# A change to a kernel

A Trainium2 kernel in raw Bass. Each change is traced through the code before it is run; then its result is given, and at the end why.

## The inputs

From the reference program:

~~~python
kernel_name = 'mk_seq_preln_d1_jaxref_r8_daf3a8'
~~~

The reference program's inputs, by name, type and shape:

~~~text
L0_attn_x: float32 [1, 2048, 256]
L0_attn_global_tokens: float32 [1, 16, 256]
L0_attn_ln_scale: float32 [256]
L0_attn_ln_bias: float32 [256]
L0_attn_Wq: float32 [256, 256]
L0_attn_Wk: float32 [256, 256]
L0_attn_Wv: float32 [256, 256]
L0_attn_Wo: float32 [256, 256]
L0_ffn_gate_w: float32 [64, 256]
L0_ffn_w_gate: float32 [64, 176, 256]
L0_ffn_w_up: float32 [64, 176, 256]
L0_ffn_w_down: float32 [64, 256, 176]
L0_ffn_sh_gate: float32 [352, 256]
L0_ffn_sh_up: float32 [352, 256]
L0_ffn_sh_down: float32 [256, 352]
~~~

## The kernel

This version passes the check below. Parts that the changes do not touch are left out, as marked.

~~~python
from contextlib import ExitStack
import concourse.bass as bass
from concourse import mybir
F32 = mybir.dt.float32
BF16 = mybir.dt.bfloat16
I32 = mybir.dt.int32
U32 = mybir.dt.uint32
ALU = mybir.AluOpType
ACT = mybir.ActivationFunctionType
AX = mybir.AxisListType
P = 128
T, D = 2048, 256
NT = T // P
DC = D // P
H, HD, G, WIN = 16, 16, 16, 32
BLK = 64
NB = P // BLK
WK = WIN + BLK
NK = WK + G
RG = 4
NJ = H // RG
HV = HD + 1
EX, TOPK, F, FS = 64, 6, 176, 352
CAP = 2 * ((T * TOPK + EX - 1) // EX)
MAIN = 256
TPE = CAP // P
FT = F - P
W1C = 2 * P + 64 + FT
# ... lines 29 to 35 stand in the diff
BIG = 1 << 15
# ... lines 37 to 42 stand in the diff
        self.off, self.i, self.coef = off, i, coef
    def __add__(self, n):
        return Step(self.off + n, self.i, self.coef)
    def __sub__(self, n):
        return self + -n
    def times(self, per, n=0):
        const = per * self.off + n
        return const if self.i is None else self.i * (per * self.coef) + const
    def turn(self, per, n=0, ring=UN):
        const = per * (self.off // ring) + n
        return const if self.i is None else self.i * (per * self.coef // ring) + const
    @property
    def slot(self):
        return self.off % UN
    @property
    def odd(self):
        return self.off % 2
    def first(self, n=1):
        return self.i is None and self.off < n
def build(nc, x, glob, ln_s, ln_b, wq, wk, wv, wo, gate, w1, w2, shg, shu, shd, out):
    rows = nc.dram_tensor("expert_rows", (EX * CAP, ROW), F32, kind="Internal").ap()
    acc_a = nc.dram_tensor("acc_a", (T + CAP, D), F32, kind="Internal").ap()
    acc_b = nc.dram_tensor("acc_b", (T + CAP, D), F32, kind="Internal").ap()
    with ExitStack() as ctx:
        def sb(name, shape, dt=F32):
            return ctx.enter_context(nc.sbuf_tensor(name, shape, dt))
        def sem(name):
            return ctx.enter_context(nc.semaphore(name))
        def sem2(name, n=2):
            return [sem(f"{name}{j}") for j in range(n)]
        PS = ctx.enter_context(nc.psum_tensor("PS", [P, 8, 512], F32))
        passed = sem("passed")
        def hold(e, sm, value):
            e.wait_ge(sm, value)
            if not isinstance(value, int):
                e.sem_inc(passed, 1)
# ... lines 79 to 85 stand in the diff
        spare1 = sb("spare1", [P, TPE])
        lns = sb("lns", [P, 2, DC])
        gT = sb("gT", [P, DC, G])
        wq_s, wk_s, wv_s, wo_s = (sb(n, [P, DC, D]) for n in ("wq_s", "wk_s", "wv_s", "wo_s"))
        gate_s = sb("gate_s", [P, DC, EX])
# ... lines 91 to 113 stand in the diff
        VS = sb("VS", [P, 2, H, HV])
        VW = sb("VW", [P, UN, NB, H, HV])
        SM = sb("SM", [P, 2, H, NK])
        smax = sb("smax", [P, 2, H])
        PT = sb("PT", [P, RG, NJ, P])
# ... lines 119 to 121 left out
        X1 = sb("X1", [P, NT, D])
        XR = sb("XR", [P, UN, ROW])
# ... lines 124 to 127 left out
        etop = sb("etop", [P, TOPK])
# ... lines 129 to 133 left out
        hot = sb("hot", [P, 2, TOPK, EX], BF16)
        half = sb("half", [P, TOPK // 2, EX], BF16)
# ... lines 136 to 144 stand in the diff
        TH = sb("TH", [P, FC, P])
        SG1 = sb("SG1", [P, FC, P])
        SH = sb("SH", [P, FC, P])
        W1 = sb("W1", [P, UN, DC, W1C])
        W2 = sb("W2", [P, UN, 2, D])
        XG = sb("XG", [P, UN, 2, ROW])
# ... lines 151 to 154 left out
        dest = sb("dest", [P, UN, 2], I32)
        SL = sb("SL", [P, 2, 2, MAIN])
# ... lines 157 to 174 stand in the diff
        vw_loaded = sem2("vw_loaded", UN)
        s_done, s_read = sem("s_done"), sem("s_read")
        max_ready, exp_ready = sem("max_ready"), sem("exp_ready")
        pt_done, pt_evac, pv_done = sem("pt_done"), sem("pt_evac"), sem("pv_done")
        ao_ready, x2_ready = sem("ao_ready"), sem("x2_ready")
        var_ready, rstd_ready = sem("var_ready"), sem("rstd_ready")
# ... lines 181 to 189 stand in the diff
        routed = sem("routed")
        g_done, u_done = sem("g_done"), sem("u_done")
        tanh_ready, sg_ready = sem("tanh_ready"), sem("sg_ready")
        sh_mul, shd_done, sh_add = sem("sh_mul"), sem("shd_done"), sem("sh_add")
        a_ready, b_ready = sem("a_ready"), sem("b_ready")
        ew_loaded = sem2("ew_loaded", UN)
        idx_ready = sem("idx_ready")
        xg_loaded = sem2("xg_loaded", UN)
# ... lines 198 to 205 left out
        S_ps = PS[:, 0:4, 0:NJ * NK].rearrange("p g (j k) -> p g j k", j=NJ)
        SM_v = SM[:, :, :, :].rearrange("p t (g j) k -> p t g j k", g=RG)
# ... lines 208 to 214 left out
        cnt_ps = PS[:, 5, D + 2 * EX:D + 3 * EX]
        down_ps = PS[:, 6, 0:D]
        V_ps = PS[:, 6, 0:D]
        WO_ps = PS[:, 6, D:2 * D]
# ... lines 219 to 222 left out
        LB, LP, LC, LD, LE, LF = 1, 2, 3, 4, 5, 6
# ... lines 224 to 230 left out
        def in_flight(engine, step):
            for j in range(UN):
                step(Step(j))
            with engine.Fori(0, EX // UN - 2) as i:
                for j in range(UN):
                    step(Step(UN + j, i, UN))
            for j in range(UN):
                step(Step(EX - UN + j))
# ... lines 239 to 260 stand in the diff
                sp.dma_start(W2[0:FT, j, 1, :], w2[bass.ds(e, 1), P:F].rearrange("e p n -> p (e n)")).then_inc(ew_loaded[j], 16)
            slots = rows.rearrange("(e t p) r -> e p t r", t=TPE, p=P)
# ... lines 263 to 274 stand in the diff
                    sp.wait_ge(v_evac, a + 1)
                    if a >= UN:
                        sp.wait_ge(pv_done, RG * (a - UN + 1))
                    v = a % UN
                    sp.dma_start(VW[WIN:WK, v, 0], VS[0:BLK, a % 2]).then_inc(vw_loaded[v], 16)
# ... lines 280 to 289 stand in the diff
                if e2 > 0 and e2 % n == 0:
                    shared_out(e2 // n - 1)
            def shared_out(g):
                n = SG // P
                sp.wait_ge(sh_add, n * (g + 1))
                sp.dma_start(acc_b[g * SG:(g + 1) * SG, :].rearrange("(t p) d -> p t d", p=P),
                             X1[:, g * n:(g + 1) * n, :]).then_inc(b_ready, 16)
            steps(step)
            n0 = MAIN // P
            sp.wait_ge(routed, 1)
# ... lines 300 to 311 left out
            with sp.If(most > MAIN):
# ... lines 313 to 318 left out
                sp.wait_ge(ew_loaded[0], 48)
            with sp.Else():
                sp.wait_ge(ew_loaded[0], 48)
            sp.wait_ge(y_stored[1], 16 * n0 * EX // UN)
            sp.wait_ge(y_stored[3], 16 * n0 * (EX // UN - 1))
            sp.dma_start(out.rearrange("(q r) d -> q (r d)", q=P), acc_b[0:T, :].rearrange("(q r) d -> q (r d)", q=P))\
              .then_inc(out_stored, 16)
# ... lines 326 to 333 stand in the diff
                              start=(d == 0), stop=(d == DC - 1))
            for d in range(DC):
# ... lines 336 to 342 stand in the diff
                    pe.wait_ge(qk_evac, b1 + 1)
                    if b1 > 0:
                        pe.wait_ge(s_read, RG * b1)
                    if b1 > 1:
                        pe.wait_ge(pt_evac, RG * (b1 - 1))
# ... lines 348 to 356 left out
                if live(d1):
# ... lines 358 to 361 left out
                    if d1 > 1:
                        pe.wait_ge(pos_read, d1 - 1)
# ... lines 364 to 366 left out
                if live(e2):
                    pe.wait_ge(sh_mul, e2 + 1)
                    for f in range(FC):
                        mm = pe.matmul(down_ps, SH[:, f, :], shd_s[:, f, :], start=(f == 0), stop=(f == FC - 1))
                    mm.then_inc(shd_done, 1)
                if live(e1):
# ... lines 373 to 378 stand in the diff
                                           start=(k == 0), stop=(k == DC - 1))
                    mm.then_inc(g_done, 1)
                if live(c):
                    pe.wait_ge(ao_ready, c + 1)
                    for k in range(DC):
                        mm = pe.transpose(AOT_ps[:, k, :], AO[:, c % 2, k * P:(k + 1) * P], ident[:, :])
# ... lines 385 to 391 stand in the diff
                        mm = pe.transpose(XT_ps[:, k, :], XN[:, a % 2, k * P:(k + 1) * P], ident[:, :])
                if live(a) or live(c):
                    mm.then_inc(tr_done, 1)
                def transposes(n):
                    pe.wait_ge(exp_ready, RG * b2 + n + 1)
                    if live(b1):
                        pe.wait_ge(s_read, RG * b1 + n + 1)
# ... lines 399 to 406 left out
                if live(a) or live(c):
                    if a > 0:
                        pe.wait_ge(v_evac, min(a, NT))
                    if c > 0:
                        pe.wait_ge(x1_ready, c)
                    if live(e2):
# ... lines 413 to 422 stand in the diff
                    mm.then_inc(vo_done, 1)
                if live(d1):
# ... lines 425 to 427 left out
                if live(d2):
                    pe.wait_ge(m_ready, d2 + 1)
                    if d2 > 0:
                        pe.wait_ge(macc_ready, d2)
                    if not live(d1):
                        pe.wait_ge(gexp_ready, NT)
                        pe.wait_ge(topi_ready, NT)
                        pe.wait_ge(pos_read, d2)
# ... lines 436 to 440 left out
                    transposes(2)
                    transposes(3)
# ... lines 443 to 448 stand in the diff
                        for k in range(DC):
                            for m in range(DC):
# ... lines 451 to 453 left out
                if live(e1):
                    pe.wait_ge(v_evac, min(a + 1, NT))
                    pe.wait_ge(x1_ready, min(c + 1, NT))
# ... lines 457 to 463 left out
                if live(b2):
# ... lines 465 to 468 left out
                    for n in range(RG):
                        pe.wait_ge(pt_evac, RG * b2 + n + 1)
                        for k in range(DC):
                            for e in range(2):
                                h = 8 * k + 2 * n + e
                                for q in range(NB):
                                    mm = pe.matmul(O_ps[q * BLK:(q + 1) * BLK, h, :],
# ... lines 476 to 482 stand in the diff
            pe.matmul(cnt_ps, ones[:, :], Macc[:, :], start=True, stop=True).then_inc(cnt_done, 1)
            pe.wait_ge(cmax_ready, 1)
            pe.wait_ge(sh_add, NT)
            most = pe.value_load(cmax[0:1, 0:1], min_val=0, max_val=T)
            def experts(base, nt):
                n = nt * P
                def rows_t(e):
                    pe.wait_ge(xg_loaded[e.slot], e.turn(16, 16 + base * 16 // UN))
# ... lines 491 to 534 left out
            with pe.If(most > MAIN):
                experts(EX, TPE - MAIN // P)
                pe.wait_ge(cmax_ready, 1)
            with pe.Else():
# ... lines 539 to 555 stand in the diff
                for k in range(NB):
                    if t < 2:
# ... lines 558 to 568 stand in the diff
                    h = NJ * g + k
                    i = act.activation(SM[:, b % 2, h], SM[:, b % 2, h], ACT.Exp, bias=smax[:, b % 2, h:h + 1])
                i.then_inc(exp_ready, 1)
            def pt_copies(b, first):
                for n in (first, first + 1):
# ... lines 574 to 576 left out
                    act.copy(PT[0:NK, n], PT_ps[:, n]).then_inc(pt_evac, 1)
            def step(s):
                a, b1, b2, c, d1, d2, e1 = (s - k for k in (0, LB, LP, LC, LD, LE, LE))
# ... lines 580 to 584 left out
                if live(e1):
                    act.wait_ge(g_done, e1 + 1)
                    if e1 > 0:
                        act.wait_ge(sg_ready, e1)
                    act.activation(TH[:, :, :], g_ps, ACT.Tanh, scale=0.5).then_inc(tanh_ready, 1)
                if live(c):
                    act.wait_ge(tr_done, c + LC + 1)
                    if c >= 2:
                        act.wait_ge(vo_done, c + LC - 1)
                    act.copy(AOT[:, c % 2], AOT_ps).then_inc(aot_evac, 1)
                if live(a):
                    act.wait_ge(tr_done, a + 1)
# ... lines 597 to 602 stand in the diff
                    i.then_inc(xt_evac, 1)
                if live(b2):
                    pt_copies(b2, 0)
                if live(b1):
# ... lines 607 to 626 left out
                if live(a):
# ... lines 628 to 638 left out
                    act.copy(KW[:, a % 2, :, 1, 0:WK], K_ps[:, :, BLK - WIN:P]).then_inc(qk_evac, 1)
                if live(b1):
                    exps(b1, 1)
                    exps(b1, 2)
# ... lines 643 to 650 stand in the diff
            def experts(base, nt):
                n = nt * P
# ... lines 653 to 675 left out
            with act.If(most > MAIN):
                experts(EX, TPE - MAIN // P)
                act.wait_ge(cmax_ready, 1)
            with act.Else():
# ... lines 680 to 701 stand in the diff
                def __call__(self, ins, held=False):
                    self.n += 1
                    ins.then_inc(self.sem, 1)
                    value = self.s.times(self.per, self.base + self.n)
                    if held:
                        hold(dve, self.sem, value)
                    else:
# ... lines 709 to 748 stand in the diff
            def link(ins):
                linked[0] += 1
                ins.then_inc(dve_l, 1)
                dve.wait_ge(dve_l, linked[0])
            def signal(ins, sm, value):
                ins.then_inc(sm, 1)
                dve.wait_ge(sm, value)
# ... lines 756 to 773 stand in the diff
                        if k == 0 and b1 >= 2:
                            dve.wait_ge(exp_ready, RG * (b1 - 1))
                        h = slice(8 * k, 8 * k + 8)
                        dve.tensor_reduce(smax[:, b1 % 2, h], SM[:, b1 % 2, h, :], AX.X, ALU.max, negate=True)\
                           .then_inc(max_ready, 1)
                if live(e1):
                    dve.wait_ge(tanh_ready, e1 + 1)
                    if e1 > 0:
                        dve.wait_ge(sh_mul, e1)
                    dve.scalar_tensor_tensor(out=SG1[:, :, :], in0=TH[:, :, :], scalar=1.0, in1=g_ps,
# ... lines 784 to 802 stand in the diff
                    idx = XR[:, d1 % UN, META:META + TOPK]
# ... lines 804 to 806 left out
                    link(dve.max(top[:, :], gate_ps))
# ... lines 808 to 823 stand in the diff
                    if c >= UN:
                        dve.wait_ge(slot_stored[c % UN], 96 * (c // UN))
                    dve.tensor_scalar(XR[:, c % UN, 0:D], X1[:, c, :], mv3[:, 0:1], rstd3[:, 0:1],
                                      ALU.subtract, ALU.mult).then_inc(x2_ready, 1)
# ... lines 828 to 834 left out
                if live(e1):
                    dve.wait_ge(sg_ready, e1 + 1)
                    dve.wait_ge(u_done, e1 + 1)
                    if e1 > 0:
                        dve.wait_ge(shd_done, e1)
                    dve.scalar_tensor_tensor(out=SH[:, :, :], in0=SG1[:, :, :], scalar=0.5, in1=u_ps,
                                             op0=ALU.mult, op1=ALU.mult).then_inc(sh_mul, 1)
                if live(b2):
                    dve.wait_ge(pv_done, RG * (b2 + 1))
                    if b2 >= 2:
                        dve.wait_ge(tr_done, b2 - 2 + LC + 1)
                    link(dve.reciprocal(rden[:, :], O_ps[:, :, HD]))
                    dve.tensor_tensor(AO[:, b2 % 2, :].rearrange("p (h v) -> p h v", h=H), O_ps[:, :, 0:HD],
# ... lines 848 to 855 stand in the diff
            def experts(base, nt, first):
                n = nt * P
                def choices(e):
                    j = e.slot
                    link = Chain(dve_e, e, NE, base * NE)
# ... lines 861 to 863 left out
                    idx, wts = (XG[:, j, 0:nt, META + k * TOPK:META + (k + 1) * TOPK] for k in range(2))
# ... lines 865 to 909 left out
        def _(pool):
            count = [0]
            def link(ins):
# ... lines 913 to 969 stand in the diff
                    pool.wait_ge(m_ready, d2 + 1)
# ... lines 971 to 988 stand in the diff
                        pool.indirect_dma_start(rows, bass.IndirectOffsetOnAxis(ap=slot[:, d2 % UN, k:k + 1], axis=0),
                                                XR[:, d2 % UN, :], None, bounds_check=EX * CAP - 1,
                                                oob_is_err=False).then_inc(slot_stored[d2 % UN], 16)
            steps(step)
            for t in range(UN):
                pool.wait_ge(slot_stored[t], 96 * NT // UN)
# ... lines 995 to 1066 left out
~~~

## The check

Each version is built for the chip and then run in the instruction-level simulator with its race detector on. The run must end, and the outputs must be finite and agree with the reference within bounds. A version can fail by a data race, a semaphore race, a deadlock, NaN or inf, wrong values, a read of memory that it has not written, or a refusal by the build. The simulator fills memory that was never written with NaN and refuses most reads of bytes that still belong to an earlier tile.

## Change 1, to the kernel above

~~~diff
--- before.py
+++ after.py
@@ -29,7 +29,7 @@
 META = D
 ROW = 272
 ZW = 2176
-ZN = EX * CAP * ROW // (P * ZW)
+ZN = EX * P * ROW // (P * ZW)
 LN_EPS = 1e-5
 SM_SCALE = float(HD) ** -0.5
 NEG = -1e30
@@ -37,6 +37,7 @@
 UN = 4
 SG = 512
 FC = 3
+NQ = NT // 4
 FSP = FC * P
 class Step:
     def __init__(self, off, i=None, coef=0):
@@ -79,7 +80,7 @@
         ident = sb("ident", [P, P])
         tri = sb("tri", [P, P], BF16)
         ones = sb("ones", [P, P], BF16)
-        mask = sb("mask", [P, 2, NB, NK])
+        mask = sb("mask", [P, NB, NK])
         parity = sb("parity", [P, 2])
         iota_e = sb("iota_e", [P, EX])
         token1 = sb("token1", [P, NT])
@@ -91,23 +92,22 @@
         shg_s = sb("shg_s", [P, DC, FSP])
         shu_s = sb("shu_s", [P, DC, FSP])
         shd_s = sb("shd_s", [P, 3, D])
-        XA = sb("XA", [P, NT, D])
         XN = sb("XN", [P, 2, D])
         stats = sb("stats", [P, NT, 6])
         mv1 = sb("mv1", [P, NT, 2])
-        mv2 = sb("mv2", [P, NT, 2])
-        rstd1 = sb("rstd1", [P, NT])
-        rstd2 = sb("rstd2", [P, NT])
-        nmean2 = sb("nmean2", [P, NT])
-        nv = sb("nv", [P, NT])
-        ni = sb("ni", [P, NT], I32)
-        ny = sb("ny", [P, NT])
-        nt_ = sb("nt_", [P, NT])
+        vt1 = sb("vt1", [P, NT])
+        rt1 = sb("rt1", [P, NT])
+        rt2 = sb("rt2", [P, NT])
+        neg1 = sb("neg1", [P, NT])
+        scale1 = sb("scale1", [P, NT])
+        shift1 = sb("shift1", [P, NT])
+        res_scale = sb("res_scale", [P, NT])
+        res_shift = sb("res_shift", [P, NT])
         stats3 = sb("stats3", [P, 6])
         mv3 = sb("mv3", [P, 2])
         rstd3 = sb("rstd3", [P, 1])
         veps = sb("veps", [P, 1])
-        power = sb("power", [P, 1])
+        power = sb("power", [P, NT])
         xnT = sb("xnT", [P, 2, DC, P])
         QT = sb("QT", [P, 2, DC, NB, 2, BLK])
         KW = sb("KW", [P, 2, DC, NB, NK])
@@ -136,9 +136,9 @@
         hotp = sb("hotp", [P, TOPK, EX])
         M = sb("M", [P, 2, EX], BF16)
         Macc = sb("Macc", [P, EX], BF16)
-        place = sb("place", [P, 2, TOPK])
+        place = sb("place", [P, TOPK])
         over = sb("over", [P, TOPK])
-        slotf = sb("slotf", [P, 2, TOPK])
+        slotf = sb("slotf", [P, TOPK])
         slot = sb("slot", [P, UN, TOPK], I32)
         cmaxf = sb("cmaxf", [P, 1])
         cmax = sb("cmax", [P, 1], I32)
@@ -157,18 +157,19 @@
         HE = sb("HE", [P, 2, 2, MAIN])
         YE = sb("YE", [P, UN, 2, D])
         zero = sb("zero", [P, ZW])
-        w_loaded = sem("w_loaded")
+        gkv_loaded, wq_loaded = sem("gkv_loaded"), sem("wq_loaded")
+        ln_loaded, wog_loaded = sem("ln_loaded"), sem("wog_loaded")
+        w2_clear = sem("w2_clear")
+        ident_ready, mask_ready = sem("ident_ready"), sem("mask_ready")
         sh_loaded = sem("sh_loaded")
         init_done = sem("init_done")
         dconst = sem("dconst")
-        zero_ready, rows_zeroed = sem("zero_ready"), sem("rows_zeroed")
+        zero_ready, tile_zeroed, tiles_zeroed = sem("zero_ready"), sem("tile_zeroed"), sem("tiles_zeroed")
         glob_done, glob_evac = sem("glob_done"), sem("glob_evac")
         x_loaded = sem2("x_loaded", 4)
-        dve_0 = sem("dve_0")
-        dve_l, pool_l = sem("dve_l"), sem("pool_l")
+        dve_l = sem("dve_l")
         norm_ready = sem("norm_ready")
-        stat1, stat2 = sem("stat1"), sem("stat2")
-        xa_ready, xn_ready, res_ready = sem("xa_ready"), sem("xn_ready"), sem("res_ready")
+        stat1, var1_ready, xn_ready = sem("stat1"), sem("var1_ready"), sem("xn_ready")
         tr_done, xt_evac, aot_evac = sem("tr_done"), sem("xt_evac"), sem("aot_evac")
         qk_done, qk_evac = sem("qk_done"), sem("qk_evac")
         vo_done, v_evac, x1_ready = sem("vo_done"), sem("v_evac"), sem("x1_ready")
@@ -181,9 +182,9 @@
         x2t_done, x2t_evac = sem("x2t_done"), sem("x2t_evac")
         gp_done = sem("gp_done")
         gmax_ready, gexp_ready, topi_ready = sem("gmax_ready"), sem("gexp_ready"), sem("topi_ready")
-        choice_ready, hot_ready, wts_ready = sem("choice_ready"), sem("hot_ready"), sem("wts_ready")
+        choice_ready, wts_ready = sem("choice_ready"), sem("wts_ready")
         m_ready, macc_ready = sem("m_ready"), sem("macc_ready")
-        pos_read, pos_ready = sem("pos_read"), sem("pos_ready")
+        pos_read = sem("pos_read")
         token_ready = sem("token_ready")
         slot_ready, slot_stored = sem("slot_ready"), sem2("slot_stored", UN)
         cnt_done, cmax_ready = sem("cnt_done"), sem("cmax_ready")
@@ -239,22 +240,27 @@
         def has(e):
             return e.i is not None or 0 <= e.off < EX
         TAIL = (4, 7)
-        NW = 8
         NE = 3
         ctx.enter_context(nc.allow_low_precision(reason="whole numbers up to 16"))
         block = ctx.enter_context(nc.Block())
+        def zero_piece(engine, t, k):
+            dst = rows.rearrange("(e t p) r -> t e (p r)", t=TPE, p=P)[t].rearrange("e (h w) -> e h w", h=2)
+            return engine.dma_start(dst[:, :, k * ZW:(k + 1) * ZW], zero[:, :])
         @block.sync
         def _(sp):
+            sp.dma_start(lns[:, 0, :], ln_s).then_inc(ln_loaded, 16)
             for q in range(4):
                 n = NT // 4
                 sp.dma_start(X1[:, q * n:(q + 1) * n, :], x[q * n * P:(q + 1) * n * P, :].rearrange("(t p) d -> p t d", p=P))\
                   .then_inc(x_loaded[q], 16)
+            sp.dma_start(lns[:, 1, :], ln_b).then_inc(ln_loaded, 16)
             chunk = "(c p) n -> p c n"
-            sp.dma_start(lns[:, 0, :], ln_s).then_inc(w_loaded, 16)
-            sp.dma_start(lns[:, 1, :], ln_b).then_inc(w_loaded, 16)
-            for dst, src in ((wq_s, wq), (wk_s, wk), (wv_s, wv), (gT, glob), (wo_s, wo), (gate_s, gate)):
-                sp.dma_start(dst[:, :, :], src.rearrange(chunk, p=P)).then_inc(w_loaded, 16)
+            for dst, src in ((wo_s, wo), (gate_s, gate)):
+                sp.dma_start(dst[:, :, :], src.rearrange(chunk, p=P)).then_inc(wog_loaded, 16)
             sp.dma_start(shg_s[:, :, 0:FS], shg.rearrange(chunk, p=P)).then_inc(sh_loaded, 16)
+            sp.dma_start(shu_s[:, :, 0:FS], shu.rearrange(chunk, p=P)).then_inc(sh_loaded, 16)
+            sp.dma_start(shd_s[:, 0:2, :], shd[0:2 * P, :].rearrange(chunk, p=P)).then_inc(sh_loaded, 16)
+            sp.dma_start(shd_s[0:FS - 2 * P, 2, :], shd[2 * P:FS, :]).then_inc(sh_loaded, 16)
             def weights(e, j):
                 sp.dma_start(W1[:, j], w1[bass.ds(e, 1)].rearrange("e p c n -> p (e c) n")).then_inc(ew_loaded[j], 16)
                 sp.dma_start(W2[:, j, 0, :], w2[bass.ds(e, 1), 0:P].rearrange("e p n -> p (e n)")).then_inc(ew_loaded[j], 16)
@@ -263,12 +269,6 @@
             def expert_rows(e, j, first, nt):
                 sp.dma_start(XG[:, j, 0:nt, :], slots[bass.ds(e, 1), :, first:first + nt, :].rearrange("e p t r -> p (e t) r"))\
                   .then_inc(xg_loaded[j], 16)
-            pieces = rows.rearrange("(p n) r -> p (n r)", p=P)
-            def zeros(first, n):
-                for k in range(first, first + n):
-                    sp.dma_start(pieces[:, k * ZW:(k + 1) * ZW], zero[:, :]).then_inc(rows_zeroed, 16)
-            sp.wait_ge(zero_ready, 1)
-            zeros(0, ZN // 2)
             def step(s):
                 a, e2 = s, s - LF
                 if live(a):
@@ -280,10 +280,15 @@
                     sp.dma_start(VW[0:WK, v, 1], VS[BLK - WIN:P, a % 2]).then_inc(vw_loaded[v], 16)
                     if a > 0:
                         sp.dma_start(VW[0:WIN, v, 0], VS[P - WIN:P, 1 - a % 2]).then_inc(vw_loaded[v], 16)
-                if s < 2:
-                    zeros(ZN // 2 + s * (ZN // 4), ZN // 4)
-                if s == 2:
-                    sp.wait_ge(dconst, 1)
+                if s == LC:
+                    na = (T + CAP) // P * D // 4
+                    sp.wait_ge(zero_ready, 1)
+                    sp.dma_start(acc_a.rearrange("(p n) d -> p (n d)", p=P).rearrange("p (n w) -> p n w", w=na),
+                                 zero[:, 0:na].unsqueeze(1).broadcast_to([P, 4, na])).then_inc(a_ready, 16)
+                    sp.dma_start(acc_b[T:T + CAP, :].rearrange("(p n) d -> p (n d)", p=P), zero[:, 0:CAP // P * D])\
+                      .then_inc(b_ready, 16)
+                if s == LF + 2:
+                    sp.wait_ge(w2_clear, 1)
                     for j in range(UN):
                         weights(j, j)
                 n = SG // P
@@ -326,8 +331,7 @@
             sp.wait_ge(out_stored, 16)
         @block.tensor
         def _(pe):
-            pe.wait_ge(w_loaded, 16 * NW)
-            pe.wait_ge(init_done, 1)
+            pe.wait_ge(gkv_loaded, 16 * 3)
             for c in range(DC):
                 for d in range(DC):
                     pe.matmul(PS[:, 6, c * G:(c + 1) * G], wk_s[:, d, c * P:(c + 1) * P], gT[:, d, :],
@@ -336,7 +340,6 @@
                 mm = pe.matmul(PS[WK:NK, 7, 0:D], gT[:, d, :], wv_s[:, d, :], start=(d == 0), stop=(d == DC - 1),
                                tile_position=(0, WK))
             mm.then_inc(glob_done, 1)
-            pe.wait_ge(dconst, 2)
             def step(s):
                 a, b1, b2, c, d1, d2, e1, e2 = (s - k for k in (0, LB, LP, LC, LD, LE, LE, LF))
                 if live(b1):
@@ -373,6 +376,8 @@
                     pe.wait_ge(qk_evac, min(a, NT))
                     if e1 > 0:
                         pe.wait_ge(sg_ready, e1)
+                    if e1 == 0:
+                        pe.wait_ge(sh_loaded, 16 * 4)
                     for f in range(FC):
                         for k in range(DC):
                             mm = pe.matmul(g_ps[:, f, :], shg_s[:, k, f * P:(f + 1) * P], X2T[:, e1 % 2, k, :],
@@ -385,7 +390,7 @@
                 if live(a):
                     pe.wait_ge(xn_ready, a + 1)
                     if a == 0:
-                        pe.wait_ge(glob_evac, 1)
+                        pe.wait_ge(ident_ready, 1)
                     else:
                         pe.wait_ge(xt_evac, a)
                     for k in range(DC):
@@ -413,10 +418,14 @@
                         pe.wait_ge(sh_add, e2 + 1)
                 if live(a):
                     pe.wait_ge(xt_evac, a + 1)
+                    if a == 0:
+                        pe.wait_ge(glob_evac, 1)
                     for m in range(DC):
                         mm = pe.matmul(V_ps, xnT[:, a % 2, m, :], wv_s[:, m, :], start=(m == 0), stop=(m == DC - 1))
                 if live(c):
                     pe.wait_ge(aot_evac, c + 1)
+                    if c == 0:
+                        pe.wait_ge(wog_loaded, 16 * 2)
                     for k in range(DC):
                         mm = pe.matmul(WO_ps, AOT[:, c % 2, k, :], wo_s[:, k, :], start=(k == 0), stop=(k == DC - 1))
                 if live(a) or live(c):
@@ -443,6 +452,8 @@
                 if live(a):
                     if a > 0:
                         pe.wait_ge(qk_evac, a)
+                    else:
+                        pe.wait_ge(wq_loaded, 16)
                     if live(e1):
                         pe.wait_ge(sg_ready, e1 + 1)
                     for ps, w in ((Q_ps, wq_s), (K_ps, wk_s)):
@@ -476,7 +487,6 @@
                                                    PT[0:NK, n, NB * k + q, e * BLK:(e + 1) * BLK],
                                                    VW[0:NK, b2 % UN, q, h, :], start=True, stop=True)
                         mm.then_inc(pv_done, 1)
-            pe.wait_ge(sh_loaded, 16 * 4)
             steps(step)
             pe.wait_ge(macc_ready, NT)
             pe.wait_ge(pos_read, NT)
@@ -539,17 +549,24 @@
                 pe.wait_ge(cmax_ready, 1)
         @block.scalar
         def _(act):
-            act.dma_start(shu_s[:, :, 0:FS], shu.rearrange("(c p) n -> p c n", p=P)).then_inc(sh_loaded, 16)
-            act.dma_start(shd_s[:, 0:2, :], shd[0:2 * P, :].rearrange("(c p) n -> p c n", p=P)).then_inc(sh_loaded, 16)
-            act.dma_start(shd_s[0:FS - 2 * P, 2, :], shd[2 * P:FS, :]).then_inc(sh_loaded, 16)
+            chunk = "(c p) n -> p c n"
+            for dst, src in ((gT, glob), (wk_s, wk), (wv_s, wv)):
+                act.dma_start(dst[:, :, :], src.rearrange(chunk, p=P)).then_inc(gkv_loaded, 16)
+            act.dma_start(wq_s[:, :, :], wq.rearrange(chunk, p=P)).then_inc(wq_loaded, 16)
+            act.wait_ge(ident_ready, 1)
+            act.activation(etop[:, 0:1], power[:, 0:1], ACT.Exp)
             act.wait_ge(zero_ready, 1)
-            na = (T + CAP) // P * D // 4
-            act.dma_start(acc_a.rearrange("(p n) d -> p (n d)", p=P).rearrange("p (n w) -> p n w", w=na),
-                          zero[:, 0:na].unsqueeze(1).broadcast_to([P, 4, na])).then_inc(a_ready, 16)
-            act.dma_start(acc_b[T:T + CAP, :].rearrange("(p n) d -> p (n d)", p=P), zero[:, 0:CAP // P * D])\
-               .then_inc(b_ready, 16)
-            act.wait_ge(w_loaded, 16 * NW)
+            for k in range(ZN):
+                zero_piece(act, 0, k).then_inc(tile_zeroed, 16)
             act.wait_ge(dconst, 2)
+            def normalise(a):
+                if a in (0, NQ):
+                    act.wait_ge(norm_ready, 1 if a == 0 else 2)
+                if a >= 2:
+                    act.wait_ge(tr_done, a - 1)
+                act.activation(XN[:, a % 2, :], X1[:, a, :], ACT.Identity,
+                               bias=shift1[:, a:a + 1], scale=scale1[:, a:a + 1]).then_inc(xn_ready, 1)
+            normalise(0)
             act.wait_ge(glob_done, 1)
             gk = PS[:, 6, 0:DC * G].rearrange("p (c g) -> p c g", c=DC)
             for t in range(UN):
@@ -558,11 +575,6 @@
                         act.copy(KW[:, t, :, k, WK:NK], gk)
                     a = act.copy(VW[WK:NK, t, k, :, 0:HD], PS[WK:NK, 7, 0:D].rearrange("p (h v) -> p h v", h=H))
             a.then_inc(glob_evac, 1)
-            def normalise(a):
-                if a >= 2:
-                    act.wait_ge(tr_done, a - 1)
-                act.activation(XN[:, a % 2, :], XA[:, a, :], ACT.Identity,
-                               bias=nmean2[:, a:a + 1], scale=rstd2[:, a:a + 1]).then_inc(xn_ready, 1)
             def exps(b, g):
                 act.wait_ge(max_ready, 2 * b + g // 2 + 1)
                 for k in range(NJ):
@@ -597,6 +609,8 @@
                     if a >= 2:
                         act.wait_ge(vo_done, a - 1)
                         act.wait_ge(qk_done, a - 1)
+                    if a == 0:
+                        act.wait_ge(ln_loaded, 32)
                     for k in range(DC):
                         i = act.activation(xnT[:, a % 2, k, :], XT_ps[:, k, :], ACT.Identity,
                                            bias=lns[:, 1, k:k + 1], scale=lns[:, 0, k:k + 1])
@@ -643,8 +657,6 @@
                     exps(b1, 3)
                 if live(a + 1):
                     normalise(a + 1)
-            act.wait_ge(norm_ready, 1)
-            normalise(0)
             steps(step)
             act.wait_ge(cmax_ready, 1)
             most = act.value_load(cmax[0:1, 0:1], min_val=0, max_val=T)
@@ -680,22 +692,14 @@
                 act.wait_ge(cmax_ready, 1)
         @block.vector
         def _(dve):
+            dve.memset(KW[:, :, :, :, :], 0.0)
+            dve.memset(VS[:, :, :, HD:HV], 1.0)
+            dve.memset(VW[WK:NK, :, :, :, HD:HV], 1.0)
+            dve.memset(VW[0:WIN, 0, 0], 1.0)
             dve.memset(zero[:, :], 0.0).then_inc(zero_ready, 1)
-            dve.memset(HE[:, :, 1, :], 0.0)
-            dve.memset(W2[:, :, 1, :], 0.0)
-            dve.memset(VS[:, :, :, HD:HV], 1.0)
-            dve.memset(VW[:, :, :, :, :], 1.0)
-            dve.memset(KW[:, :, :, :, :], 0.0)
-            dve.memset(Macc[:, :], 0.0)
-            dve.memset(XR[:, :, :], 0.0)
-            dve.memset(shg_s[:, :, FS:FSP], 0.0)
-            dve.memset(shu_s[:, :, FS:FSP], 0.0)
-            dve.memset(shd_s[FS - 2 * P:P, 2, :], 0.0)
-            dve.memset(ones[:, :], 1.0).then_inc(dconst, 1)
-            dve.wait_ge(init_done, 1)
+            dve.wait_ge(ident_ready, 1)
             dve.tensor_reduce(parity[:, :], ident[:, :].rearrange("p (b e d) -> p e b d", e=2, d=HD), AX.XY, ALU.add)\
-               .then_inc(dconst, 1)
-            dve.wait_ge(dconst, 2)
+               .then_inc(dconst, 2)
             class Chain:
                 def __init__(self, sem, s, per, base=0):
                     self.sem, self.s, self.per, self.n, self.base = sem, s, per, 0, base
@@ -709,40 +713,23 @@
                         dve.wait_ge(self.sem, value)
                 def end(self):
                     assert self.n == self.per, (self.n, self.per)
-            def rsqrt(link, dst, var, n):
-                v, y, t, b = nv[:, 0:n], ny[:, 0:n], nt_[:, 0:n], ni[:, 0:n]
-                link(dve.tensor_scalar(v, var, LN_EPS, None, ALU.add))
-                link(dve.tensor_scalar(b, v.bitcast(I32), 1, None, ALU.logical_shift_right))
-                link(dve.tensor_scalar(y.bitcast(I32), b, -1.0, float(0x5F3759DF), ALU.mult, ALU.add))
-                link(dve.tensor_scalar(v, v, -0.5, None, ALU.mult))
-                for k in range(3):
-                    link(dve.tensor_tensor(t, y, y, ALU.mult))
-                    link(dve.tensor_tensor(t, t, v, ALU.mult))
-                    link(dve.scalar_tensor_tensor(out=dst if k == 2 else y, in0=t, scalar=1.5, in1=y,
-                                                  op0=ALU.add, op1=ALU.mult))
-            link0 = Chain(dve_0, Step(0), 0)
-            for t in range(NT):
-                if t % (NT // 4) == 0:
-                    dve.wait_ge(x_loaded[t // (NT // 4)], 16)
-                dve.bn_stats(stats[:, t, :], X1[:, t, :]).then_inc(stat1, 1)
-            dve.wait_ge(stat1, NT)
-            for t in range(NT):
-                dve.bn_aggr(mv1[:, t, :], stats[:, t, :]).then_inc(stat1, 1)
-            dve.wait_ge(stat1, 2 * NT)
-            rsqrt(link0, rstd1[:, :], mv1[:, :, 1], NT)
-            for t in range(NT):
-                dve.tensor_scalar(XA[:, t, :], X1[:, t, :], mv1[:, t, 0:1], rstd1[:, t:t + 1], ALU.subtract, ALU.mult)\
-                   .then_inc(xa_ready, 1)
-            for t in range(NT):
-                dve.wait_ge(xa_ready, t + 1)
-                dve.bn_stats(stats[:, t, :], XA[:, t, :]).then_inc(stat2, 1)
-            dve.wait_ge(stat2, NT)
-            for t in range(NT):
-                dve.bn_aggr(mv2[:, t, :], stats[:, t, :]).then_inc(stat2, 1)
-            dve.wait_ge(stat2, 2 * NT)
-            rsqrt(link0, rstd2[:, :], mv2[:, :, 1], NT)
-            dve.scalar_tensor_tensor(out=nmean2[:, :], in0=mv2[:, :, 0], scalar=-1.0, in1=rstd2[:, :],
-                                     op0=ALU.mult, op1=ALU.mult).then_inc(norm_ready, 1)
+            for q in range(4):
+                dve.wait_ge(x_loaded[q], 16)
+                for t in range(q * NQ, (q + 1) * NQ):
+                    dve.bn_stats(stats[:, t, :], X1[:, t, :]).then_inc(stat1, 1)
+                for t in range(q * NQ, (q + 1) * NQ):
+                    dve.wait_ge(stat1, t + 1)
+                    dve.bn_aggr(mv1[:, t, :], stats[:, t, :]).then_inc(var1_ready, 1)
+                if q == 0:
+                    dve.memset(Macc[:, :], 0.0)
+                    dve.memset(ones[:, :], 1.0)
+                    dve.memset(XR[:, :, META:ROW], 0.0)
+                    dve.memset(shg_s[:, :, FS:FSP], 0.0)
+                    dve.memset(shu_s[:, :, FS:FSP], 0.0)
+                    dve.memset(shd_s[FS - 2 * P:P, 2, :], 0.0)
+                    dve.memset(HE[:, :, 1, :], 0.0)
+                    dve.memset(W2[:, :, 1, :], 0.0).then_inc(w2_clear, 1)
+            dve.wait_ge(w2_clear, 1)
             def split(v):
                 return v.rearrange("p (c k) n -> p c k n", c=DC)
             linked = [0]
@@ -756,18 +743,26 @@
             def step(s):
                 b1, b2, c, d1, d2, e1, e2 = (s - k for k in (LB, LP, LC, LD, LE, LE, LF))
                 if live(b1):
-                    mk = mask[:, 0 if b1 == 0 else 1]
+                    if b1 == 0:
+                        dve.wait_ge(mask_ready, 1)
+                        mk = mask[:, :, :].unsqueeze(1).broadcast_to([P, DC, NB, NK])
+                    else:
+                        mk = mask[:, 1, :].unsqueeze(1).broadcast_to([P, NJ, NK])
                     for g in range(RG):
                         if g % 2 == 0:
                             dve.wait_ge(s_done, 2 * b1 + g // 2 + 1)
                         if g == 0 and b1 >= 2:
                             dve.wait_ge(pt_done, RG * (b1 - 1))
-                        dve.scalar_tensor_tensor(out=split(SM_v[:, b1 % 2, g]), in0=split(S_ps[:, g]), scalar=SM_SCALE,
-                                                 in1=mk.unsqueeze(1).broadcast_to([P, DC, NB, NK]),
+                        sm, sp_ = SM_v[:, b1 % 2, g], S_ps[:, g]
+                        if b1 == 0:
+                            sm, sp_ = split(sm), split(sp_)
+                        dve.scalar_tensor_tensor(out=sm, in0=sp_, scalar=SM_SCALE,
+                                                 in1=mk,
                                                  op0=ALU.mult, op1=ALU.add).then_inc(s_read, 1)
                 if live(e2):
                     dve.wait_ge(shd_done, e2 + 1)
-                    dve.tensor_tensor(X1[:, e2, :], down_ps, X1[:, e2, :], ALU.add).then_inc(sh_add, 1)
+                    dve.scalar_tensor_tensor(out=X1[:, e2, :], in0=down_ps, scalar=res_shift[:, e2:e2 + 1], in1=X1[:, e2, :],
+                                             op0=ALU.add, op1=ALU.add).then_inc(sh_add, 1)
                 if live(b1):
                     for k in range(2):
                         dve.wait_ge(s_read, RG * b1 + 2 * k + 2)
@@ -784,19 +779,18 @@
                                              op0=ALU.add, op1=ALU.mult).then_inc(sg_ready, 1)
                 if live(c):
                     dve.wait_ge(vo_done, c + LC + 1)
-                    if c == 0:
-                        dve.wait_ge(res_ready, 4)
+                    if c in (0, NQ):
+                        dve.wait_ge(norm_ready, 1 if c == 0 else 2)
                     x1 = X1[:, c, :]
-                    signal(dve.tensor_tensor(x1, WO_ps, x1, ALU.add), x1_ready, c + 1)
+                    signal(dve.scalar_tensor_tensor(out=x1, in0=x1, scalar=res_scale[:, c:c + 1], in1=WO_ps,
+                                                    op0=ALU.mult, op1=ALU.add), x1_ready, c + 1)
                     link(dve.bn_stats(stats3[:, :], x1))
                     if c > 0:
                         dve.wait_ge(x2_ready, c)
-                    dve.bn_aggr(mv3[:, :], stats3[:, :]).then_inc(var_ready, 1)
+                    link(dve.bn_aggr(mv3[:, :], stats3[:, :]))
+                    dve.tensor_scalar(veps[:, :], mv3[:, 1:2], LN_EPS, None, ALU.add).then_inc(var_ready, 1)
                 if live(d2):
                     dve.wait_ge(gp_done, d2 + 2)
-                    dve.wait_ge(m_ready, d2 + 1)
-                    if d2 >= 2:
-                        dve.wait_ge(slot_ready, d2 - 1)
                     signal(dve.tensor_tensor(hotp[:, :, :], hot[:, d2 % 2],
                                              pos_ps.unsqueeze(1).broadcast_to([P, TOPK, EX]), ALU.mult), pos_read, d2 + 1)
                 if live(d1):
@@ -808,16 +802,23 @@
                     dve.tensor_scalar(gmax[:, :], top[:, 0:1], -1.0, None, ALU.mult).then_inc(gmax_ready, 1)
                     signal(dve.max_index(topi[:, :], top[:, :], gate_ps), topi_ready, d1 + 1)
                 if live(d2):
-                    signal(dve.tensor_reduce(place[:, d2 % 2, :], hotp[:, :, :], AX.X, ALU.add), pos_ready, d2 + 1)
+                    link(dve.tensor_reduce(place[:, :], hotp[:, :, :], AX.X, ALU.add))
+                    link(dve.tensor_scalar(over[:, :], place[:, :], float(CAP - 1), float(BIG), ALU.is_gt, ALU.mult))
+                    link(dve.scalar_tensor_tensor(out=slotf[:, :], in0=XR[:, d2 % UN, META:META + TOPK], scalar=float(CAP),
+                                                  in1=place[:, :], op0=ALU.mult, op1=ALU.add))
+                    if d2 >= UN:
+                        dve.wait_ge(slot_stored[d2 % UN], 96 * (d2 // UN))
+                    signal(dve.tensor_tensor(slot[:, d2 % UN, :], slotf[:, :], over[:, :], ALU.add), slot_ready, d2 + 1)
                 if live(d1):
                     link(dve.tensor_copy(idx, topi[:, 0:TOPK]))
                     if d1 >= 2:
-                        dve.wait_ge(m_ready, d1 - 1)
-                        dve.wait_ge(slot_ready, d1 - 1)
-                    dve.tensor_tensor(hot[:, d1 % 2], iota_e[:, :].unsqueeze(1).broadcast_to([P, TOPK, EX]),
-                                      idx.unsqueeze(2).broadcast_to([P, TOPK, EX]), ALU.is_equal).then_inc(hot_ready, 1)
-                    dve.tensor_scalar(slotf[:, d1 % 2, :], idx, float(CAP), -float(BIG * (CAP - 1)), ALU.mult, ALU.add)\
-                       .then_inc(choice_ready, 1)
+                        dve.wait_ge(macc_ready, d1 - 1)
+                    n = TOPK // 2
+                    link(dve.tensor_tensor(hot[:, d1 % 2], iota_e[:, :].unsqueeze(1).broadcast_to([P, TOPK, EX]),
+                                           idx.unsqueeze(2).broadcast_to([P, TOPK, EX]), ALU.is_equal))
+                    link(dve.tensor_tensor(half[:, :, :], hot[:, d1 % 2, 0:n, :], hot[:, d1 % 2, n:2 * n, :], ALU.add))
+                    link(dve.tensor_tensor(half[:, 0, :], half[:, 0, :], half[:, 1, :], ALU.add))
+                    signal(dve.tensor_tensor(M[:, d1 % 2, :], half[:, 0, :], half[:, 2, :], ALU.add), m_ready, d1 + 1)
                 if live(c):
                     dve.wait_ge(var_ready, c + 1)
                     dve.wait_ge(rstd_ready, c + 1)
@@ -848,8 +849,7 @@
                                       rden[:, :].unsqueeze(2).broadcast_to([P, H, HD]), ALU.mult).then_inc(ao_ready, 1)
             steps(step)
             dve.wait_ge(cnt_done, 1)
-            dve.tensor_reduce(cmaxf[:, :], cnt_ps, AX.X, ALU.max).then_inc(dconst, 1)
-            dve.wait_ge(dconst, 3)
+            link(dve.tensor_reduce(cmaxf[:, :], cnt_ps, AX.X, ALU.max))
             dve.tensor_copy(cmax[:, :], cmaxf[:, :]).then_inc(cmax_ready, 1)
             dve.wait_ge(cmax_ready, 1)
             most = dve.value_load(cmax[0:1, 0:1], min_val=0, max_val=T)
@@ -913,57 +913,61 @@
                 count[0] += 1
                 ins.then_inc(cst, 1)
                 pool.wait_ge(cst, count[0])
+            pool.memset(power[:, :], -0.5)
             link(pool.memset(ident[:, :], 0.0))
-            link(pool.memset(power[:, :], -0.5))
-            link(pool.affine_select(out=ident[:, :], in_=ident[:, :], compare_op=ALU.not_equal, fill=1.0, base=0,
-                                    pattern=[[-1, P]], channel_multiplier=1))
-            link(pool.memset(tri[:, :], 1.0))
+            pool.affine_select(out=ident[:, :], in_=ident[:, :], compare_op=ALU.not_equal, fill=1.0, base=0,
+                               pattern=[[-1, P]], channel_multiplier=1).then_inc(ident_ready, 1)
+            pool.iota(iota_e[:, :], pattern=[[1, EX]], base=0, channel_multiplier=0, allow_small_or_imprecise_dtypes=True)
+            pool.iota(token1[:, :], pattern=[[P, NT]], base=1, channel_multiplier=1, allow_small_or_imprecise_dtypes=True)
+            pool.iota(spare1[:, :], pattern=[[P, TPE]], base=T + 1, channel_multiplier=1,
+                      allow_small_or_imprecise_dtypes=True).then_inc(init_done, 1)
+            def norms(first, n):
+                r = slice(first, first + n)
+                mean, var, p = mv1[:, r, 0], mv1[:, r, 1], power[:, 0:n]
+                pool.wait_ge(var1_ready, first + n)
+                link(pool.tensor_scalar(vt1[:, r], var, LN_EPS, None, ALU.add))
+                pool.tensor_scalar(neg1[:, r], mean, -1.0, None, ALU.mult)
+                link(pool.tensor_tensor(rt1[:, r], vt1[:, r], p, ALU.pow))
+                link(pool.tensor_tensor(vt1[:, r], var, rt1[:, r], ALU.mult))
+                link(pool.tensor_tensor(vt1[:, r], vt1[:, r], rt1[:, r], ALU.mult))
+                link(pool.tensor_scalar(vt1[:, r], vt1[:, r], LN_EPS, None, ALU.add))
+                link(pool.tensor_tensor(rt2[:, r], vt1[:, r], p, ALU.pow))
+                pool.tensor_tensor(res_shift[:, r], neg1[:, r], rt1[:, r], ALU.mult)
+                link(pool.tensor_tensor(scale1[:, r], rt1[:, r], rt2[:, r], ALU.mult))
+                pool.tensor_scalar(res_scale[:, r], rt1[:, r], 1.0, None, ALU.add)
+                pool.tensor_tensor(shift1[:, r], neg1[:, r], scale1[:, r], ALU.mult).then_inc(norm_ready, 1)
+            norms(0, NQ)
+            pool.memset(tri[:, :], 1.0)
+            link(pool.memset(mask[:, :, :], 0.0))
             link(pool.affine_select(out=tri[:, :], in_=tri[:, :], compare_op=ALU.is_gt, fill=0.0, base=0,
                                     pattern=[[1, P]], channel_multiplier=-1))
-            link(pool.memset(mask[:, :, :, :], 0.0))
             for e in range(2):
-                for t in range(2):
-                    for k in range(NB):
-                        mk = mask[e * BLK:(e + 1) * BLK, t, k, 0:WK]
-                        link(pool.affine_select(out=mk, in_=mk, compare_op=ALU.is_gt, fill=NEG, base=0,
-                                                pattern=[[1, WK]], channel_multiplier=-1))
-                        link(pool.affine_select(out=mk, in_=mk, compare_op=ALU.is_ge, fill=NEG, base=WIN,
-                                                pattern=[[-1, WK]], channel_multiplier=1))
-            link(pool.memset(mask[:, 0, 0, 0:WIN], NEG))
-            link(pool.iota(iota_e[:, :], pattern=[[1, EX]], base=0, channel_multiplier=0,
-                           allow_small_or_imprecise_dtypes=True))
-            link(pool.iota(token1[:, :], pattern=[[P, NT]], base=1, channel_multiplier=1,
-                           allow_small_or_imprecise_dtypes=True))
-            pool.iota(spare1[:, :], pattern=[[P, TPE]], base=T + 1, channel_multiplier=1,
-                      allow_small_or_imprecise_dtypes=True).then_inc(init_done, 1)
-            for q in range(4):
-                n = NT // 4
-                pool.wait_ge(xa_ready, n * (q + 1))
-                pool.tensor_tensor(X1[:, q * n:(q + 1) * n, :], X1[:, q * n:(q + 1) * n, :], XA[:, q * n:(q + 1) * n, :],
-                                   ALU.add).then_inc(res_ready, 1)
-            linked = [0]
-            def then(ins):
-                linked[0] += 1
-                ins.then_inc(pool_l, 1)
-                pool.wait_ge(pool_l, linked[0])
+                mk = mask[e * BLK:(e + 1) * BLK, :, 0:WK]
+                link(pool.affine_select(out=mk, in_=mk, compare_op=ALU.is_gt, fill=NEG, base=0,
+                                        pattern=[[0, NB], [1, WK]], channel_multiplier=-1))
+                link(pool.affine_select(out=mk, in_=mk, compare_op=ALU.is_ge, fill=NEG, base=WIN,
+                                        pattern=[[0, NB], [-1, WK]], channel_multiplier=1))
+            pool.memset(mask[:, 0, 0:WIN], NEG).then_inc(mask_ready, 1)
+            pool.wait_ge(zero_ready, 1)
+            for k in range(ZN // 2):
+                zero_piece(pool, 1, k).then_inc(tiles_zeroed, 16)
+            norms(NQ, NT - NQ)
+            for k in range(ZN // 2, ZN):
+                zero_piece(pool, 1, k).then_inc(tiles_zeroed, 16)
             def step(s):
                 c, d1, d2 = s - LC, s - LD, s - LE
                 if live(c):
                     pool.wait_ge(var_ready, c + 1)
                     if c > 0:
                         pool.wait_ge(x2_ready, c)
-                    then(pool.tensor_scalar(veps[:, :], mv3[:, 1:2], LN_EPS, None, ALU.add))
-                    pool.tensor_tensor(rstd3[:, :], veps[:, :], power[:, :], ALU.pow).then_inc(rstd_ready, 1)
+                    pool.tensor_tensor(rstd3[:, :], veps[:, :], power[:, 0:1], ALU.pow).then_inc(rstd_ready, 1)
+                if c * 2 in range(ZN):
+                    for k in (2 * c, 2 * c + 1):
+                        zero_piece(pool, 2, k).then_inc(tiles_zeroed, 16)
                 if live(d1):
-                    xr = XR[:, d1 % UN, :]
-                    pool.wait_ge(hot_ready, d1 + 1)
-                    n = TOPK // 2
-                    then(pool.tensor_tensor(half[:, :, :], hot[:, d1 % 2, 0:n, :], hot[:, d1 % 2, n:2 * n, :], ALU.add))
-                    then(pool.tensor_tensor(half[:, 0, :], half[:, 0, :], half[:, 1, :], ALU.add))
-                    if d1 >= 2:
-                        pool.wait_ge(macc_ready, d1 - 1)
-                    pool.tensor_tensor(M[:, d1 % 2, :], half[:, 0, :], half[:, 2, :], ALU.add).then_inc(m_ready, 1)
-                    pool.tensor_copy(xr[:, META + 2 * TOPK:META + 2 * TOPK + 1], token1[:, d1:d1 + 1])\
+                    if d1 >= UN:
+                        pool.wait_ge(slot_stored[d1 % UN], 96 * (d1 // UN))
+                    pool.tensor_copy(XR[:, d1 % UN, META + 2 * TOPK:META + 2 * TOPK + 1], token1[:, d1:d1 + 1])\
                         .then_inc(token_ready, 1)
                 if live(d2):
                     pool.wait_ge(gp_done, d2 + 2)
@@ -971,18 +975,11 @@
                     if d2 > 0:
                         pool.wait_ge(macc_ready, d2)
                     pool.tensor_tensor(Macc[:, :], Macc[:, :], M[:, d2 % 2, :], ALU.add).then_inc(macc_ready, 1)
-                    pool.wait_ge(pos_ready, d2 + 1)
-                    pool.wait_ge(choice_ready, d2 + 1)
-                    pos = place[:, d2 % 2, :]
-                    then(pool.tensor_scalar(over[:, :], pos, float(BIG), float(BIG * (CAP - 1)), ALU.mult, ALU.max))
-                    then(pool.tensor_tensor(over[:, :], over[:, :], pos, ALU.add))
-                    then(pool.tensor_tensor(over[:, :], over[:, :], slotf[:, d2 % 2, :], ALU.add))
-                    if d2 >= UN:
-                        pool.wait_ge(slot_stored[d2 % UN], 96 * (d2 // UN))
-                    pool.tensor_copy(slot[:, d2 % UN, :], over[:, :]).then_inc(slot_ready, 1)
+                    if d2 == 0:
+                        pool.wait_ge(tile_zeroed, 16 * ZN)
+                    if d2 in (1, 2):
+                        pool.wait_ge(tiles_zeroed, 16 * ZN * d2)
                     pool.wait_ge(slot_ready, d2 + 1)
-                    if d2 == 0:
-                        pool.wait_ge(rows_zeroed, 16 * ZN)
                     pool.wait_ge(wts_ready, d2 + 1)
                     pool.wait_ge(token_ready, d2 + 1)
                     for k in range(TOPK):
~~~

### Trace

1. Hunks in order.
- `ZN` becomes 64·128·272/(128·2176) = 8. `NQ` = 4. `mask` loses one axis.
- `XA`, `mv2`, `rstd*` and `nmean2` go. `vt1`, `rt1`, `rt2`, `neg1`, `scale1`, `shift1`, `res_scale` and `res_shift` come, and `power` widens. `place` and `slotf` become single-buffered.
- Semaphores: `w_loaded` is split into `gkv_loaded`, `wq_loaded`, `ln_loaded` and `wog_loaded`. `rows_zeroed` becomes `tile_zeroed` and `tiles_zeroed`. `w2_clear`, `ident_ready`, `mask_ready` and `var1_ready` are new.
- `zero_piece` is added. SP loads move; acc zeroing moves to SP at `s == LC`, and the first expert weights to `s == LF + 2`.
- PE waits move to first uses.
- ACT loads gT/wk/wv/wq, warms Exp, zeroes row tile 0, and normalises raw X1.
- DVE: fewer memsets at its start, one statistics pass, a new mask view, the residual form, the slot arithmetic and the M sum.
- Pool: `norms`, the mask, zeroing of row tiles 1 and 2, a shorter step.

2. Algebra. The first norm has variance `var*rt1²`, so `scale1 = rt1*rt2` and `shift1 = -mean*scale1`. The residual is `x*(1+rt1) - mean*rt1`. Is the shift lost in `in0=x1, scalar=res_scale[:, c:c + 1]`? The third norm removes a per-token constant, and `scalar=res_shift[:, e2:e2 + 1]` adds it before `sh_add`. The values agree.

3. Norm ordering. `norms(0, NQ)` waits `var1_ready` 4, and `norms(4, 12)` waits 16. DVE waits each `x_loaded[q]` first. ACT waits `norm_ready` 1 at a=0 and 2 at a=4, as DVE does at c=0 and c=4. `res_shift` for e2=4 is read at s=10, after DVE's c=4 at s=7. `neg1`, unlinked, is followed by several linked Pool instructions before its read. `power[:, 0:n]` needs 12 of 16 columns. Closed by `pool.wait_ge(var1_ready, first + n)`.

4. Removed PE waits. `wv_s`, `wk_s` and `gT` wait for all 48 of `gkv_loaded`; `wq_s` for 16; `wo_s` and `gate_s` for 32 at c=0, s=3, before the gate at s=4. The shared weights wait 64 at e1=0. Their zero pads are DVE memsets before its first step, and PE has waited `s_read` by then. Global results in banks 6 and 7 are overwritten first by V in bank 6, after `pe.wait_ge(glob_evac, 1)`, and later instructions on PE follow. Where `XT_ps` lies is left out, so that overlap stays open; `V_ps` and `WO_ps` fill bank 6.

5. VW was once filled with ones. Now the rows are: WK:NK, column HD from the memset and 0:HD from ACT; 0:WK of half 1 and WIN:WK of half 0 from DMA with VS's ones; 0:WIN of half 0 from DMA for a>0. For a=0 that region is `dve.memset(VW[0:WIN, 0, 0], 1.0)`. All are written before PE reads.

6. Mask. For b1>0 `mask[:, 1, :]` broadcast over NJ=4 equals the old t=1 mask, whose halves were alike. For b1=0 the split view keeps NEG at `mask[:, 0, 0:WIN]`. `mask_ready` follows it. `tri` is linked earlier on Pool, so `mask_ready` through DVE's `m_ready` orders PE's read of it.

7. Slots. The largest valid slot is 63·384+383 = 24575; an overflow adds 32768, above the bound. DVE links each stage. M[d1%2] waits `macc_ready` d1-1, and the earlier `gp_done` wait of d2 covers PE's read of that half. `slot` waits 96·(d2//4). A cycle? At step s DVE needs macc index s-6, made by Pool in step s-1 from M written in step s-2. No cycle. XR columns 0:D are written by `x2`, 256:272 by the memset.

8. Expert weights wait `w2_clear`, incremented by the W2 memset itself. acc_a's zero is 4·1216 columns, acc_b's 768, inside ZW=2176. `.then_inc(dconst, 2)` adds 2 on a compute instruction, while the Trainium skill's overview gives compute semaphores by 1; whether the builder objects is not shown.

9. Zeroing geometry. `dst` for one t is [64, 2, 17408]; eight pieces of 2176 cover it. Each holds 278528 elements, as does `zero` [128, 2176]. The ranks differ; nothing printed shows a refusal.

10. Which rows must be clear when? Tile d2=0 gives positions up to 127, d2=1 up to 255, d2=2 up to 383. So scatter 0 needs row tile 0, scatter 1 tile 1, scatter 2 tile 2. Tile 0: ACT's eight DMAs alone raise `tile_zeroed`, and the wait is 128, the total. Sound.

11. Tile 1: `zero_piece(pool, 1, k).then_inc(tiles_zeroed, 16)` for eight pieces, 128 in all. Tile 2 uses the same semaphore: `if c * 2 in range(ZN)` is true for c=0,1,2,3, two pieces each, at s=3,4,5,6. Pool at d2=1 is in s=6. By then all eight pieces of tile 2 have been issued in program order, the last two in this same step. The wait is `tiles_zeroed >= 16 * ZN * d2` = 128, with 256 increments possible.

12. Is anything else holding tile 2 back until tile 1 has landed? Pool waits `var_ready`, `x2_ready`, `gp_done`, `m_ready`, `slot_ready`, `wts_ready`, `token_ready`; at d2=0 `tile_zeroed`, which counts ACT's DMAs only. No wait on `tiles_zeroed` comes before s=6. Does the shared Pool queue order them? The Trainium skill's DMA page says that completion is not in order across the 16 engines, and that two DMAs in flight sharing one semaphore let a partial wait pass early, since the later one's engine completions fill the count. So 128 may be reached with part of tile 1 missing, and scatter 1 may then meet a late zero write. The total wait of 256 at d2=2 is sound.

13. Weighing. The one firm fault is the partial wait on `tiles_zeroed` at d2=1: increments of tiles 1 and 2 can both meet it, whatever the timing happens to be. A data race on `rows` would follow only where positions reach 128. The forecast is a semaphore race at that wait; a pass remains possible if the simulator takes one issuing queue's DMAs as completing in order.

Verdict before the run: it fails with a semaphore race (chance of passing: 27 in 100).

### Result

The version failed with a semaphore race.

~~~text
SemaphoreRace: Pool (I-6702) waits for semaphore $113 tiles_zeroed >= 128, which can be met by Pool (I-6622) (incremented it to 16), Pool (I-6623) (incremented it to 32), Pool (I-6624) (incremented it to 48), Pool (I-6625) (incremented it to 64), Pool (I-6645) (incremented it to 80), Pool (I-6646) (incremented it to 96), Pool (I-6647) (incremented it to 112), Pool (I-6648) (incremented it to 128) and also by Pool (I-6651) (incremented it to 144), Pool (I-6652) (incremented it to 160), Pool (I-6656) (incremented it to 176), Pool (I-6657) (incremented it to 192), Pool (I-6662) (incremented it to 208), Pool (I-6663) (incremented it to 224), Pool (I-6693) (incremented it to 240), Pool (I-6694) (incremented it to 256): on hardware the wait may pass after either.
~~~

## Trying a fix

Steps 11 to 13 found it. The message's wait `tiles_zeroed >= 128` is the one at `d2` = 1: I-6622 to I-6648 are the eight row tile 1 pieces, I-6651 to I-6694 the eight row tile 2 pieces. The repair must give each tile its own count.

~~~diff
--- before.py
+++ after.py
@@ -165,5 +165,5 @@
         init_done = sem("init_done")
         dconst = sem("dconst")
-        zero_ready, tile_zeroed, tiles_zeroed = sem("zero_ready"), sem("tile_zeroed"), sem("tiles_zeroed")
+        zero_ready, tile_zeroed, tiles_zeroed = sem("zero_ready"), sem("tile_zeroed"), sem2("tiles_zeroed")
         glob_done, glob_evac = sem("glob_done"), sem("glob_evac")
         x_loaded = sem2("x_loaded", 4)
@@ -951,8 +951,8 @@
             pool.wait_ge(zero_ready, 1)
             for k in range(ZN // 2):
-                zero_piece(pool, 1, k).then_inc(tiles_zeroed, 16)
+                zero_piece(pool, 1, k).then_inc(tiles_zeroed[0], 16)
             norms(NQ, NT - NQ)
             for k in range(ZN // 2, ZN):
-                zero_piece(pool, 1, k).then_inc(tiles_zeroed, 16)
+                zero_piece(pool, 1, k).then_inc(tiles_zeroed[0], 16)
             def step(s):
                 c, d1, d2 = s - LC, s - LD, s - LE
@@ -964,5 +964,5 @@
                 if c * 2 in range(ZN):
                     for k in (2 * c, 2 * c + 1):
-                        zero_piece(pool, 2, k).then_inc(tiles_zeroed, 16)
+                        zero_piece(pool, 2, k).then_inc(tiles_zeroed[1], 16)
                 if live(d1):
                     if d1 >= UN:
@@ -979,5 +979,5 @@
                         pool.wait_ge(tile_zeroed, 16 * ZN)
                     if d2 in (1, 2):
-                        pool.wait_ge(tiles_zeroed, 16 * ZN * d2)
+                        pool.wait_ge(tiles_zeroed[d2 - 1], 16 * ZN)
                     pool.wait_ge(slot_ready, d2 + 1)
                     pool.wait_ge(wts_ready, d2 + 1)
~~~

Each semaphore now receives exactly eight increments of 16, and each wait asks for all 128, so no later piece can stand in for an earlier one. All pieces are issued before their waits, so no deadlock arises. One more semaphore is taken. Tile 2 zeroing may still be in flight during scatters 0 and 1, whose positions stay below 256; a detector that counts the whole of `rows` would object. Left-out lines could also hide a second fault. A pass is likelier than not. Chance of passing: 75 in 100.

The patched version passed the check.

The run confirms that `tiles_zeroed[0]` and `tiles_zeroed[1]`, each waited for at its full 128, satisfy the check; the patched version was not run on a chip. The patch cures the fault: at d2 = 1 tile 2's pieces no longer count. It adds no wait, keeps tile 2's zeroing in flight beside scatters 0 and 1, and costs one more semaphore. The objection to that overlap which the forecast feared did not appear. That the repair "must" give each tile its own count was too strict: all sixteen pieces are issued before the wait at d2 = 1, so asking there for the whole 256 would also remove the fault, but it would hold scatter 1 for tile 2 as well.

## Why change 1 failed

Rule, from the message: a wait must not be reachable by different sets of increments. A later increment is safe if it is ordered after the wait, or after the increments that the wait counted; tile 2's pieces were ordered after neither.

Before the change, one wait for `rows_zeroed` at `16 * ZN`, with `ZN` then 24, stood before the first scatter and asked for that semaphore's whole total.

On a chip the early pass is real: the Trainium skill's page on DMA says that DMAs sharing a semaphore let a later one's engine completions fill the count. Lost rows would follow only if scatter 1 uses a position of 128 or more, so harm depends on the routing; not run.

The trace in hindsight. The forecast was right. Steps 11 and 12 decided it, and both hold. Step 1's `rstd*` is too wide, since only `rstd1` and `rstd2` go and `rstd3` stays.

The patched version keeps `.then_inc(dconst, 2)` and the `zero_piece` geometry, so the doubts of steps 8 and 9 about the builder are settled for this check. Step 4's doubt about `XT_ps` rested on a left-out line and is settled only as far as the simulator. The possible row race of step 13 was not reported; the patched version waits for tile 1's whole total before scatter 1, so it lacks it.

To carry over. When a change lets several batches of DMAs share one semaphore, check at each wait for a partial count whether a later batch can already have been issued with nothing ordering its increments after those of the earlier batch; if so, the count does not show that the earlier batch has landed.
